# A change to a kernel

A Trainium2 kernel in raw Bass. Each change is traced through the code before it is run; then its result is given, and at the end why.

## The inputs

From the reference program:

~~~python
kernel_name = 'mk_adj_preln_d4_adj_r2_816b52'
~~~

The reference program's inputs, by name, type and shape:

~~~text
x: float32 [128, 64, 128]
adj: float32 [64, 64]
L0_gnn_W1: float32 [256, 128]
L0_gnn_b1: float32 [256]
L0_gnn_g1: float32 [256]
L0_gnn_be1: float32 [256]
L0_gnn_W2: float32 [128, 256]
L0_gnn_b2: float32 [128]
L0_gnn_g2: float32 [128]
L0_gnn_be2: float32 [128]
L1_gnn_Wg0: float32 [128, 128]
L1_gnn_bg0: float32 [128]
L1_gnn_Wg1: float32 [128, 128]
L1_gnn_bg1: float32 [128]
L1_gnn_Wih: float32 [4, 512, 128]
L1_gnn_Whh: float32 [4, 512, 128]
L1_gnn_bih: float32 [4, 512]
L1_gnn_bhh: float32 [4, 512]
L2_gnn_W1: float32 [128, 128]
L2_gnn_b1: float32 [128]
L2_gnn_W2: float32 [128, 128]
L2_gnn_b2: float32 [128]
L3_gnn_W1: float32 [128, 256]
L3_gnn_W2: float32 [256, 512]
L3_gnn_W3: float32 [512, 128]
~~~

## The kernel

This version passes the check below. Parts that the changes do not touch are left out, as marked.

~~~python
import itertools
from contextlib import ExitStack
import numpy as np
import concourse.bass as bass
from concourse import mybir
F32 = mybir.dt.float32
ALU = mybir.AluOpType
ACT = mybir.ActivationFunctionType
AX = mybir.AxisListType.X
P = 128
GRAPHS, NODES, D = 128, 64, 128
TOKENS = GRAPHS * NODES
TILES = TOKENS // P
CH = 512
TPC = CH // P
NK = 4
SG = NK * CH
ITER = TOKENS // SG
NCHUNK = TOKENS // CH
EPS = 1e-5
MAX_SKIP = 4
SET = SG // 2
# ... lines 23 to 28 left out
def constants():
# ... lines 30 to 41 left out
    t["grid"] = np.arange(M)[None, :] + 1 + M * (p // NODES)
# ... lines 43 to 45 left out
    t["half"] = np.full((P, 1), 0.5)
# ... lines 47 to 55 left out
    at, out = 0, {}
# ... lines 57 to 60 left out
class Steps:
    def __init__(self, before, names):
        self.before, self.names = before, names
    def at(self, i, name):
        return i * len(self.names) + (self.before + self.names.index(name) + 1)
# ... lines 66 to 68 left out
    def end(self):
        return self.before + ITER * len(self.names)
BEGUN = 1
LN = ["stats", "aggr", "shift"]
LNP = ["var", "rstd"]
WHOLE_LN = ["apart", "both", "sum", "square", "mean_sum", "minus_mean", "between", "var", "rstd", "shift"]
A_PE = Steps(BEGUN, ["agg", "w1"])
A_ACT = Steps(BEGUN, ["norm", "aggT", "y"])
A_DVE = Steps(BEGUN, ["stats"])
B_PE = Steps(A_PE.end, ["w2"])
B_ACT = Steps(A_ACT.end, ["bn_relu", "y"])
B_DVE = Steps(A_DVE.end, ["bn_stats"])
class Order:
    def __init__(self, before, steps):
        self.before, self.steps = before, steps
    def at(self, i, name):
        return self.before + self.steps.index((i, name)) + 1
    @property
    def end(self):
        return self.before + len(self.steps)
GRAPH = ["agg", "g0", "g1", "agg2"]
C_PE = Order(B_PE.end, [(0, n) for n in ["turn"] + GRAPH]
             + [(j, n) for i in range(ITER) for j, names in ((i + 1, ["turn"]), (i - 1, ["turn_h"]), (i + 1, GRAPH))
                if 0 <= j < ITER for n in names])
C_ACT = Order(B_ACT.end, [(i, n) for i in range(ITER) for n in ["bn", "norm", "aggT", "relu0", "g1T"] + ["h"] * (i > 0)])
C_DVE = Order(B_DVE.end, [(0, n) for n in ["add"] + LN + ["bias"]]
              + [(j, n) for i in range(ITER) for j, names in ((i + 1, ["add"]), (i - 1, ["add_h"]), (i + 1, ["bias"]))
                 if 0 <= j < ITER for n in names])
LN3 = [n + "3" for n in LN]
LNP3 = [n + "3" for n in LNP]
def two_layers(before, start, ahead, middle, last):
    steps = list(start)
    for i in range(ITER):
        steps += middle(i)
        if i + 2 < ITER:
            steps += ahead(i)
        else:
            steps += last(i)
    return Order(before, steps)
def of(i, *names):
    return [(i, n) for n in names]
D_PE = two_layers(C_PE.end, of(0, "agg", "turn_h", "w1") + of(1, "agg") + of(0, "w2", "back") + of(1, "w1", "w2", "back")
                  + of(0, "mix1"),
                  lambda i: of(i + 2, "agg") + of(i, "mix3") + of(i + 2, "w1", "w2", "back") + of(i + 1, "mix1"),
                  lambda i: of(i, "s1", "mix2", "s2a", "s2b", "s3"),
                  lambda i: of(i + 1, "mix1") * (i + 1 < ITER) + of(i, "mix3"))
D_ACT = two_layers(C_ACT.end, of(0, "norm") + of(1, "norm") + of(0, "aggT", "hid") + of(1, "aggT", "hid")
                   + of(0, "norm3", "mix1T"),
# ... lines 117 to 123 stand in the diff
                   lambda i: [],
                   lambda i: of(i + 1, *LN3, "half3") * (i + 1 < ITER) + of(i, "add3"))
A_POOL = Steps(BEGUN, WHOLE_LN)
C_POOL = Order(A_POOL.end, [(0, n) for n in LNP + ["h"]])
D_POOL = two_layers(C_POOL.end, of(0, *LNP3), lambda i: of(i + 2, *LNP) + of(i + 1, *LNP3), lambda i: [],
                    lambda i: of(i + 1, *LNP3) * (i + 1 < ITER))
LSTM = [(1, 0, 0), (1, 0, 1)] + [(p, s, 0) for p in range(2, MAX_SKIP + 1) for s in range(p)]
GATE = {"i": 0, "f": 1, "g": 2, "o": 3}
TASKS = {
    (0, 1, 1): ("turn", 0), (1, 0, 1): ("turn", 1), (1, 1, 1): ("turn", 2), (2, 0, 1): ("turn", 3),
    (2, 1, 1): ("turn_h", 0), (3, 0, 1): ("turn_h", 1), (3, 1, 0): ("turn_h", 2), (3, 1, 1): ("turn_h", 3),
# ... lines 135 to 137 left out
    (8, 0, 1): ("agg2", 0), (8, 1, 1): ("agg2", 1), (9, 0, 1): ("agg2", 2), (9, 1, 1): ("agg2", 3),
# ... lines 139 to 144 left out
DONE_BY = {"turn": "add", "turn_h": "add_h", "agg": "aggT", "g0": "relu0", "g1": "g1T", "agg2": "bias"}
def tasks(i, r, q):
    for part in range(2):
        if (r, q, part) in TASKS:
            name, k = TASKS[r, q, part]
            j = i - 1 if name == "turn_h" else i + 1
# ... lines 151 to 154 left out
def lstm_steps():
    pe, act, pool = [], [], []
    for r, (p, s, _) in enumerate(LSTM):
        pe += [f"{g}{r}" for g in gates(s)]
        act += [f"{g}{r}" for g in gates(s)] + [f"tanh{r}"]
        pool += [f"ig{r}"] + ([f"fc{r}", f"c{r}"] if s else []) + [f"h{r}"]
    return Steps(BEGUN, pe), Steps(BEGUN, act), Steps(BEGUN, pool)
R_PE, R_ACT, R_POOL = lstm_steps()
LAST_GATES = [f"{g}{len(LSTM) - 1}" for g in gates(1)[1:]]
L0_FIRST = NCHUNK + 3
AFTER_STATS = 5
# ... lines 166 to 184 stand in the diff
def lead_in(*names):
    return sorted((LEAD_IN[n][0] + LEAD_IN[n][1] * k, n, k) for n in names for k in range(NK))
FIRST_AV = 11.5
def build(nc, x_in, cst_in, w_in, adj_in, out):
    ctx = ExitStack()
    with ctx:
        def sb(name, shape):
            return ctx.enter_context(nc.sbuf_tensor(name, shape, F32))
        def sem(name):
            return ctx.enter_context(nc.semaphore(name))
        def sems(name, n):
            return [sem(f"{name}{k}") for k in range(n)]
# ... lines 197 to 204 left out
        X = sb("X", [P, TILES * D])
# ... lines 206 to 208 left out
        PS = ctx.enter_context(nc.psum_tensor("PS", [P, 8, 512], F32))
# ... lines 210 to 248 left out
        lnv = sb("lnv", [P, 3, NK * TPC])
        stats = sb("stats", [P, NK, TPC, 6])
        lnp = sb("lnp", [P, NK, 5, TPC])
        mv = sb("mv", [P, NK, TPC, 2])
        rstd = sb("rstd", [P, NK, TPC])
        shift = sb("shift", [P, NK, TPC])
        rstd3 = sb("rstd3", [P, NK, TPC])
        shift3 = sb("shift3", [P, NK, TPC])
        T0 = sb("T0", [P, NK, CH])
        T1 = sb("T1", [P, NK, 2 * CH])
        T3 = sb("T3", [P, NK, CH])
# ... lines 260 to 265 left out
        H0 = LAT[:, 6144:6144 + SG]
        H1 = sb("H1", [P, SG])
# ... lines 268 to 272 left out
        ld_cst, ld_w, ld_adj, st_out = sem("ld_cst"), sem("ld_w"), sem("ld_adj"), sem("st_out")
        ld_x = sems("ld_x", ITER)
        prep_dve, prep_pe = sem("prep_dve"), sem("prep_pe")
        hh_S, hh_x, hh_row, hh_v, hh_av = sem("hh_S"), sem("hh_x"), sem("hh_row"), sem("hh_v"), sem("hh_av")
        hh_upd = sem("hh_upd")
        hh_ops, grid_ops, twist_ops = sem("hh_ops"), sem("grid_ops"), sem("twist_ops")
        grid_cnt, grid_sum = sem("grid_cnt"), sem("grid_sum")
        bn1_ready, bn2_ready = sem("bn1_ready"), sem("bn2_ready")
        hidden_seen = sem("hidden_seen")
        bn_ops = sem("bn_ops")
        pe_done, act_done, dve_done = sems("pe_done", NK), sems("act_done", NK), sems("dve_done", NK)
        pool_done = sems("pool_done", NK)
        degree, degree_root, norm2, norm_root, hh_norm2, hh_norm, hh_rec = (
            sem(n) for n in ("degree", "degree_root", "norm2", "norm_root", "hh_norm2", "hh_norm", "hh_rec"))
# ... lines 287 to 293 stand in the diff
            return bass.ds(i * (NK * n) + k * n, n)
        def wT(name, p, g):
            a = woff[name][0] + (p - 1) * 512 + GATE[g] * P
            return wts[:, a:a + P]
        def lstm_in(buf, q, p, s, part):
            if p == 1:
                return buf[:, q * SET + part * 512:q * SET + (part + 1) * 512], 512
            nw = NODES // p
            v = buf[:, q * SET:(q + 1) * SET].rearrange("p (c n b) -> p c n b", c=2, b=SGR // 2)
            return v[:, :, s:s + p * (nw - 1) + 1:p, :], SGR * nw
        def by_tile_of_set(i, k):
            v = H(i)[:, (k // 2) * SET:(k // 2 + 1) * SET].rearrange("p (m b) -> p b m", b=SGR // 2)
            return v[:, (k % 2) * TPC:(k % 2 + 1) * TPC, :]
# ... lines 307 to 329 left out
        def half_of(k, side):
            return T1[:, k, side * CH:(side + 1) * CH]
        def graph_half(k, g, to, side):
            odd = k % 2
            there = PS[:, 2 * (k - odd + g) + side, odd * 256:(odd + 1) * 256]
            at = g ^ odd
            return by_graph(half_of(k, to))[:, :, at, :], there.rearrange("p (t n) -> p t n", t=TPC)
# ... lines 337 to 343 left out
        def _(sp):
# ... lines 345 to 347 left out
            sp.dma_start(X[:, 0:SG], x_in[:, 0:SG]).then_inc(ld_x[0], 16)
            sp.dma_start(wts[:, :], w_in).then_inc(ld_w, 16)
            for i in range(1, ITER):
                sp.dma_start(X[:, i * SG:(i + 1) * SG], x_in[:, i * SG:(i + 1) * SG]).then_inc(ld_x[i], 16)
            for i in range(ITER):
                for k in range(NK):
                    sp.wait_ge(dve_done[k], D_DVE.at(i, "add3"))
                    a = i * SG + k * CH
                    sp.dma_start(out[:, a:a + CH], X[:, a:a + CH]).then_inc(st_out, 16)
            sp.wait_ge(st_out, 16 * NCHUNK)
        @block.tensor
        def _(pe):
# ... lines 360 to 388 left out
            def eigen_products(lo):
                for k in range(lo, REFLECTIONS):
                    yield PACE_AV
# ... lines 392 to 396 left out
                for n in range(ROUNDS):
                    yield PACE_GRID[n]
# ... lines 399 to 404 left out
                yield PACE_TWIST
# ... lines 406 to 433 left out
            def agg(c):
                i, k = divmod(c, NK)
                pe.wait_ge(act_done[k], A_ACT.at(i, "norm"))
                if c >= 3:
                    pe.wait_ge(act_done[(c - 3) % NK], A_ACT.at((c - 3) // NK, "y"))
                for t in range(TPC):
                    j = mm(l0_banks(c)[:, 0, t * P:(t + 1) * P], T0[:, k, t * P:(t + 1) * P], BDHT[:, :])
                j.then_inc(pe_done[k], 1)
            def w1(c):
                i, k = divmod(c, NK)
                pe.wait_ge(act_done[k], A_ACT.at(i, "aggT"))
                for h in range(2):
                    j = mm(l0_banks(c)[:, h, :], W("w1T")[:, h * P:(h + 1) * P], T1[:, k, 0:CH])
                j.then_inc(pe_done[k], 1)
            def w2_halves(c):
                i, k = divmod(c, NK)
                pe.wait_ge(act_done[k], B_ACT.at(i, "bn_relu"))
                if c >= 6:
                    pe.wait_ge(act_done[(c - 6) % NK], B_ACT.at((c - 6) // NK, "y"))
                for h in range(2):
                    j = mm(PS[:, c % 6, :], W("w2T")[:, h * P:(h + 1) * P], T1[:, k, h * CH:(h + 1) * CH],
# ... lines 455 to 458 left out
            for r in range(REFLECTED):
# ... lines 460 to 467 left out
                elif is_chunk(2 * m):
                    second = itertools.chain(w2_halves(2 * m), w2_halves(2 * m + 1))
                    for _ in range(3 if m else 2):
# ... lines 471 to 474 left out
                for _ in second:
                    pass
            def tiles(b, k, lhs, rhs):
                for t in range(TPC):
                    j = mm(b[:, t * P:(t + 1) * P], lhs[:, t * P:(t + 1) * P], rhs)
                j.then_inc(pe_done[k], 1)
            pe.wait_ge(hh_S, REFLECTED + 1)
            old_row(eb(0)[:, (REFLECTED % 2) * NODES:], REFLECTED).then_inc(hh_row, 1)
            small = eigen_products(REFLECTED)
            next(small)
            clock, due = [0.0], [FIRST_AV]
            def send():
# ... lines 487 to 493 stand in the diff
                    there[i, k, name] = clock[0]
                while due[0] is not None and due[0] <= clock[0]:
                    send()
            PRODUCT = CH * 4 / 2400
            def product(j, name, k, o):
                if name == "turn":
                    pe.wait_ge(act_done[k], C_ACT.at(j, "bn"))
                    for t in range(TPC):
                        m = nc.tensor.transpose(o[:, t * P:(t + 1) * P], T1[:, k, t * P:(t + 1) * P], ident)
                    m.then_inc(pe_done[k], 1)
                elif name == "turn_h":
                    pe.wait_ge(pool_set[k // 2], R_POOL.start(j + 1))
                    for t in range(TPC):
                        m = nc.tensor.transpose(o[:, t * P:(t + 1) * P], by_tile_of_set(j, k)[:, t, :], ident)
                    m.then_inc(pe_done[k], 1)
                elif name == "agg":
                    pe.wait_ge(act_done[k], C_ACT.at(j, "norm"))
                    tiles(o, k, T0[:, k, :], BDP[:, :])
                elif name == "g0":
                    pe.wait_ge(act_done[k], C_ACT.at(j, "aggT"))
                    mm(o, W("wg0"), T1[:, k, 0:CH]).then_inc(pe_done[k], 1)
                elif name == "g1":
                    pe.wait_ge(act_done[k], C_ACT.at(j, "relu0"))
                    tiles(o, k, T0[:, k, :], W("wg1"))
                else:
                    pe.wait_ge(act_done[k], C_ACT.at(j, "g1T"))
                    tiles(o, k, T1[:, k, 0:CH], BDR[:, :])
                spend(0.5 if name in ("turn", "turn_h") else PRODUCT if name == "g0" else 0.98, j, k, name)
            held = [None]
            def task(j, name, k):
                if held[0]:
                    before, what, c = held[0]
                    if what in ("agg", "g0", "g1"):
                        pe.wait_ge(act_done[c], C_ACT.at(before, DONE_BY[what]))
                    else:
                        pe.wait_ge(dve_done[c], C_DVE.at(before, DONE_BY[what]))
                product(j, name, k, task_bank)
                held[0] = (j, name, k)
            def lstm(i):
                rank = [[], []]
                for r, (p, s, part) in enumerate(LSTM):
                    there[i, r, "round"] = clock[0]
                    for q in range(2):
                        x, n = lstm_in(H(i), q, p, s, part)
                        todo = {half: (j, name, k) for half, j, name, k in tasks(i, r, q)}
                        if r == 0:
                            for k in (2 * q, 2 * q + 1):
                                if i:
                                    pe.wait_ge(act_done[k], C_ACT.at(i, "h"))
# ... lines 543 to 546 left out
                        def input_part(g):
# ... lines 548 to 553 left out
                            G = PS[:, 3 * q + m % 3, 0:n]
# ... lines 555 to 560 left out
                        for at, g in enumerate(gates(s)):
                            if s:
                                G, _ = ahead[at] if at < 3 else input_part(g)
                                j = mm(G, wT("whhT", p, g), LB[:, q, HP, 0:n], start=False)
                            else:
                                _, j = input_part(g)
# ... lines 567 to 572 left out
            for at, name, k in lead_in("turn", *GRAPH):
                clock[0] = max(clock[0], at)
                if name == "agg":
                    if k == 0:
                        pe.wait_ge(prep_dve, PREP["biases"])
                    pe.wait_ge(dve_done[k], C_DVE.at(0, "add"))
# ... lines 579 to 581 left out
            while due[0] is not None:
                clock[0] = max(clock[0], due[0])
# ... lines 584 to 591 left out
            def nodes_of_two(k, buf, weights, side):
                for n, (t, odd) in enumerate(itertools.product(range(TPC), range(2))):
                    for cross in range(2):
                        for g in range(2):
# ... lines 596 to 599 left out
                            if n == 2 * TPC - 1 and cross and not g:
                                j.then_inc(pe_done[k], 1)
                j.then_inc(pe_done[k + 1], 1)
            def nodes_of_hidden(k):
                for t in range(TPC):
                    for c in range(2):
                        for cross in range(2):
                            for g in range(2):
                                f = g ^ cross
                                a, b = (c * TPC + t) * NODES, t * 256 + c * P + f * NODES
# ... lines 610 to 612 left out
            def l2_agg(i):
                for k in range(0, NK, 2):
                    for c in (k, k + 1):
                        pe.wait_ge(act_done[c], D_ACT.at(i, "norm"))
                        if i == 1:
                            pe.wait_ge(dve_done[c], D_DVE.at(0, "add_h"))
# ... lines 619 to 621 left out
                    nodes_of_two(k, T3 if i == 1 else T0, BDU, l2_side(i))
            def l2_w1(i):
                for k in range(NK):
                    for c in (k, k ^ 1):
                        pe.wait_ge(act_done[c], D_ACT.at(i, "aggT"))
                        pe.wait_ge(dve_done[c], D_DVE.at(i, "half"))
                    mm(l2_bank(i, k), W("l2w1"), half_of(k, l2_side(i))).then_inc(pe_done[k], 1)
            def l2_w2(i):
                for k in range(NK):
                    pe.wait_ge(act_done[k], D_ACT.at(i, "hid"))
                    tiles(l2_bank(i, k), k, T0[:, k, :], W("l2w2"))
            def l2_back(i):
                for k in range(0, NK, 2):
                    for c in (k, k + 1):
                        pe.wait_ge(dve_done[c], D_DVE.at(i, "o"))
                    back_of_two(k, BDUT, l2_side(i))
            def l3_mix1(i):
                for k in range(0, NK, 2):
                    for c in (k, k + 1):
                        pe.wait_ge(act_done[c], D_ACT.at(i, "norm3"))
                        if i == 0:
                            pe.wait_ge(dve_done[c], D_DVE.at(0, "add"))
                        elif mix1_side(i):
                            pe.wait_ge(dve_done[c], D_DVE.at(i - 1, "add3"))
                    nodes_of_two(k, T3, BDST, mix1_side(i))
            def l3_products(i):
                for k in range(NK):
                    for c in (k, k ^ 1):
                        pe.wait_ge(act_done[c], D_ACT.at(i, "mix1T"))
                        pe.wait_ge(dve_done[c], D_DVE.at(i, "half3"))
                    if i + 1 < ITER:
                        pe.wait_ge(dve_done[k], D_DVE.at(i + 1, "add"))
                    else:
                        pe.wait_ge(dve_done[k], D_DVE.at(i - 1, "add3"))
# ... lines 656 to 659 left out
                for k in range(NK):
                    pe.wait_ge(act_done[k], D_ACT.at(i, "relu1"))
                    nodes_of_hidden(k)
                for half, before in ((0, "mix2T"), (1, "relu2a")):
                    for k in range(NK):
                        pe.wait_ge(act_done[k], D_ACT.at(i, before))
# ... lines 666 to 671 left out
                for k in range(NK):
                    pe.wait_ge(act_done[k], D_ACT.at(i, "relu2b"))
                    for t in range(TPC):
                        for c in range(4):
                            j = mm(banks(k)[:, 1, t * P:(t + 1) * P], R2[:, k, c * CH + t * P:c * CH + (t + 1) * P],
                                   W("l3w3")[:, c * P:(c + 1) * P], start=(c == 0), stop=(c == 3))
                    j.then_inc(pe_done[k], 1)
            def l3_mix3(i):
                for k in range(0, NK, 2):
                    for c in (k, k + 1):
                        pe.wait_ge(act_done[c], D_ACT.at(i, "s3"))
                    back_of_two(k, BDST, 1)
            l2_agg(0)
            pe.wait_ge(dve_done[NK - 1], C_DVE.end)
            for k in range(NK):
                product(ITER - 1, "turn_h", k, odd_bank(k))
# ... lines 688 to 710 left out
        def _(act):
            begin(act, act_done, act_set)
            def copy(k, dst, src, before, fn=ACT.Copy, **kw):
                act.wait_ge(pe_done[k], before)
                nc.scalar.activation(dst, src, fn, **kw).then_inc(act_done[k], 1)
            def norm_tiles(i, k, name, before, free, to=T0, scale=rstd, shifted=shift, by=None):
                act.wait_ge((by or dve_done)[k], before)
                act.wait_ge(pe_done[k], free)
                for t in range(TPC):
                    a = i * SG + k * CH + t * P
                    j = nc.scalar.activation(to[:, k, t * P:(t + 1) * P], X[:, a:a + P], ACT.Relu,
                                             bias=shifted[:, k, t:t + 1], scale=scale[:, k, t:t + 1])
                j.then_inc(act_done[k], 1)
            act.wait_ge(ld_cst, 16)
            nc.scalar.activation(scratch[:, :], C("half"), ACT.Sigmoid)
            for n in range(L0_FIRST):
                if n == 2:
                    act.wait_ge(ld_w, 16)
                if is_chunk(n - 1):
                    i, k = divmod(n - 1, NK)
                    norm_tiles(i, k, "norm", A_POOL.at(i, "shift"), A_PE.start(i), by=pool_done)
                if is_chunk(n - 2):
                    i, k = divmod(n - 2, NK)
                    act.wait_ge(pe_done[k], A_PE.at(i, "w1"))
                    for h in range(2):
                        j = nc.scalar.activation(Y1[:, h, (n - 2) * CH:(n - 1) * CH], l0_banks(n - 2)[:, h, :],
                                                 ACT.Identity, bias=W("b1")[:, h:h + 1])
                    j.then_inc(act_done[k], 1)
                if is_chunk(n - 1):
                    i, k = divmod(n - 1, NK)
                    copy(k, T1[:, k, 0:CH], l0_banks(n - 1)[:, 0, :], A_PE.at(i, "agg"))
            act.wait_ge(bn1_ready, 1)
            for c in range(NCHUNK + 2):
                if is_chunk(c):
                    i, k = divmod(c, NK)
                    act.wait_ge(pe_done[k], B_PE.start(i))
                    for h in range(2):
                        j = nc.scalar.activation(T1[:, k, h * CH:(h + 1) * CH], Y1[:, h, c * CH:(c + 1) * CH],
                                                 ACT.Relu, bias=bnv[:, 6 + h:7 + h], scale=bnv[:, 4 + h:5 + h])
                    j.then_inc(act_done[k], 1)
                if is_chunk(c - 2):
                    i, k = divmod(c - 2, NK)
                    copy(k, Y2[:, (c - 2) * CH:(c - 1) * CH], PS[:, (c - 2) % 6, :], B_PE.at(i, "w2"), ACT.Identity,
                         bias=W("b2"))
            act.wait_ge(bn2_ready, 1)
            def bn(i, k):
                act.wait_ge(pe_done[k], B_PE.end if i == 0 else C_PE.at(i - 1, "agg2"))
                nc.scalar.activation(T1[:, k, 0:CH], Y2[:, i * SG + k * CH:i * SG + (k + 1) * CH], ACT.Identity,
                                     bias=bnv[:, 13:14], scale=bnv[:, 12:13]).then_inc(act_done[k], 1)
            def norm(i, k):
                if i:
                    act.wait_ge(ln_ready, i)
                    act.wait_ge(pe_done[k], C_PE.at(i - 1, "g1"))
                else:
                    act.wait_ge(dve_done[k], C_DVE.at(0, "shift"))
                for t in range(TPC):
                    a = i * SG + k * CH + t * P
                    j = nc.scalar.activation(T0[:, k, t * P:(t + 1) * P], X[:, a:a + P], ACT.Relu,
                                             bias=shift[:, k, t:t + 1], scale=rstd[:, k, t:t + 1])
                j.then_inc(act_done[k], 1)
            def after(i, name, k, b):
                if name in ("agg", "g1"):
                    copy(k, T1[:, k, 0:CH], b, C_PE.at(i, name))
                elif name == "g0":
                    copy(k, T0[:, k, :], b, C_PE.at(i, "g0"), ACT.Relu, bias=W("bg0"))
                elif name == "agg2":
                    act.wait_ge(dve_done[k], C_DVE.at(i, "bias"))
                    nc.scalar.activation(by_tile_of_set(i, k),
                                         T1[:, k, CH:2 * CH].rearrange("p (t m) -> p t m", t=TPC), ACT.Relu)\
                        .then_inc(act_done[k], 1)
            for at, name, k in lead_in("bn", "norm", "aggT", "relu0", "g1T"):
                if name == "bn":
                    bn(0, k)
                elif name == "norm":
                    norm(0, k)
                else:
                    after(0, {"aggT": "agg", "relu0": "g0", "g1T": "g1"}[name], k, l1_bank(k))
            for i in range(ITER):
                rank = [0, 0]
                late = []
                for r, (p, s, part) in enumerate(LSTM):
                    for q in range(2):
                        _, n = lstm_in(H(i), q, p, s, part)
                        act.wait_ge(pool_set[q], R_POOL.at(i, f"h{r - 1}") if r else R_POOL.start(i))
                        for at, g in enumerate(gates(s)):
# ... lines 796 to 802 left out
                            if at == 0:
                                for j, name, k in late:
                                    after(j, name, k, task_bank)
                                late = []
                            for half, j, name, k in tasks(i, r, q):
                                if name in ("agg", "g0", "g1") and at == (2 if half == 0 else len(gates(s)) - 1):
                                    after(j, name, k, task_bank)
                        late = [(j, name, k) for _, j, name, k in tasks(i, r, q) if name == "agg2"]
                        if i + 1 < ITER:
                            for k in SCALED.get((r, q), ()):
                                bn(i + 1, k)
                            for k in NORMED.get((r, q), ()):
# ... lines 815 to 822 stand in the diff
            def both(k):
                return banks(k).rearrange("p b n -> p (b n)")
            def agg_rows(i):
                for k in range(NK):
                    act.wait_ge(pe_done[k ^ 1], D_PE.at(i, "agg"))
                    copy(k, *graph_half(k, 0, l2_side(i), l2_side(i)), D_PE.at(i, "agg"))
            def hidden_rows(i):
                for k in range(NK):
                    copy(k, T0[:, k, :], l2_bank(i, k), D_PE.at(i, "w1"), ACT.Relu, bias=W("l2b1"))
            def norm3(i, k):
                norm_tiles(i, k, "norm3", D_DVE.at(i, "shift3"), D_PE.at(i - 1, "mix1") if i else D_PE.at(1, "agg"),
                           T3, rstd3, shift3)
# ... lines 835 to 845 left out
            for i in range(ITER):
# ... lines 847 to 850 left out
                for k in range(NK):
                    copy(k, R2[:, k, 0:1024], both(k), D_PE.at(i, "s2a"), ACT.Relu)
                    if i + 2 < ITER:
                        norm_tiles(i + 2, k, "norm", D_DVE.at(i + 2, "shift"), D_PE.at(i + 1, "w2"))
                for k in range(NK):
                    copy(k, R2[:, k, 1024:2048], both(k), D_PE.at(i, "s2b"), ACT.Relu)
                for k in range(NK):
                    copy(k, T1[:, k, CH:2 * CH], banks(k)[:, 1, :], D_PE.at(i, "s3"))
# ... lines 859 to 866 left out
        def _(pool):
            begin(pool, pool_done, pool_set)
            mh = C("minus_half")
            def root(ap, out=None, e=None):
                o = ap if out is None else out
                return nc.gpsimd.tensor_tensor(o, ap, mh[:, 0:1] if e is None else e, ALU.pow)
# ... lines 873 to 875 left out
            def layer_norm_roots(i, k, st, dst, sfx="", to=rstd):
                pool.wait_ge(dve_done[k], dst.at(i, "aggr" + sfx))
                nc.gpsimd.tensor_scalar(to[:, k, :], mv[:, k, :, 1], EPS, None, ALU.add).then_inc(pool_done[k], 1)
                pool.wait_ge(pool_done[k], st.at(i, "var" + sfx))
                nc.gpsimd.tensor_tensor(to[:, k, :], to[:, k, :], mh[:, 0:TPC], ALU.pow).then_inc(pool_done[k], 1)
            def whole_layer_norm(i, k):
# ... lines 882 to 884 left out
                even, odd, m2_even, m2_odd = (stats[:, k, :, n] for n in (1, 4, 2, 5))
                apart, mean2, m2, between, var = (lnp[:, k, n, :] for n in range(5))
                pool.wait_ge(dve_done[k], A_DVE.at(i, "stats"))
# ... lines 888 to 900 left out
                g.tensor_tensor(rstd[:, k, :], var, mh[:, 0:TPC], ALU.pow).then_inc(pool_done[k], 1)
                see("rstd")
                g.tensor_tensor(shift[:, k, :], mean2, rstd[:, k, :], ALU.mult).then_inc(pool_done[k], 1)
# ... lines 904 to 909 left out
            for r in range(REFLECTED):
                pool.wait_ge(hh_norm2, r + 1)
                root(sc[:, 36:37], sc[:, 3:4], C("half")).then_inc(hh_norm, 1)
# ... lines 913 to 920 left out
            for k in range(NK):
                layer_norm_roots(0, k, C_POOL, C_DVE)
            for k in range(NK):
                pool.wait_ge(dve_done[k], C_DVE.at(0, "bias"))
                nc.gpsimd.tensor_scalar(by_tile_of_set(0, k), T1[:, k, CH:2 * CH].rearrange("p (t m) -> p t m", t=TPC),
# ... lines 926 to 946 left out
            for i in range(ITER):
                if i > 0 and i + 1 < ITER:
                    for k in range(NK):
                        layer_norm_roots(i + 1, k, D_POOL, D_DVE)
                for k in range(NK):
                    layer_norm_roots(i, k, D_POOL, D_DVE, "3", rstd3)
        @block.vector
        def _(dve):
            begin(dve, dve_done)
# ... lines 956 to 959 left out
            def before_next():
                return l1_next[0] is not None and (taken[0] >= len(sent) or l1_next[0] <= sent[taken[0]])
            def busy(us):
                dclock[0] += us
# ... lines 964 to 1024 left out
            norm, sg, hd, nc_, guard, m_, y_, beta = (s1(n) for n in (3, 4, 7, 8, 9, 11, 14, 5))
# ... lines 1026 to 1038 left out
            def inverse_root(x, y, do, wait):
                do(v.tensor_scalar(y.bitcast(I32), x.bitcast(I32), 1, None, ALU.logical_shift_right))
                wait()
                do(v.tensor_scalar(y.bitcast(I32), y.bitcast(I32), -1.0, float(0x5F3759DF), ALU.mult, ALU.add))
                wait()
# ... lines 1044 to 1113 left out
            def reflection(k):
# ... lines 1115 to 1117 left out
                def aside():
                    behind = update(k - 1) if k > REFLECTED else iter(())
# ... lines 1120 to 1181 left out
            def tail():
# ... lines 1183 to 1213 left out
                for r in range(ROUNDS):
                    gop(v.memset(Z[:, HALF, :], 1.0))
                    gop(v.tensor_scalar(xn, C("grid" if r else "spread"), s1(2), s1(1), ALU.mult, ALU.add))
# ... lines 1217 to 1271 left out
                    half = NODES
# ... lines 1273 to 1447 left out
            def do(ins):
                ln[0] += 1
                ins.then_inc(ln_ops, 1)
            def wait():
                dve.wait_ge(ln_ops, ln[0])
            def moments():
                return (mv[:, :, :, n].rearrange("p k t -> p (k t)") for n in range(2))
            def norm_roots(do, wait, later, to=rstd):
                x, y, a = lnv[:, 0, :], lnv[:, 1, :], lnv[:, 2, :]
                _, var = moments()
                do(v.tensor_scalar(x, var, EPS, None, ALU.add))
                yield later()
                wait()
                do(v.tensor_scalar(y.bitcast(I32), x.bitcast(I32), -0.5, ROOT_MAGIC, ALU.mult, ALU.add))
                yield later()
                wait()
                for c, by in ((-ROOT_C, y), (ROOT_A, a)):
                    do(v.tensor_tensor(a, y, y, ALU.mult))
                    yield later()
                    wait()
                    do(v.tensor_tensor(a, a, x, ALU.mult))
                    yield later()
                    wait()
                    do(v.scalar_tensor_tensor(by, a, c, by, ALU.add, ALU.mult))
                    yield later()
                    wait()
                do(v.scalar_tensor_tensor(y, a, ROOT_B, y, ALU.add, ALU.mult))
                yield later()
                wait()
                do(v.tensor_scalar(to[:, :, :].rearrange("p k t -> p (k t)"), y, ROOT_SCALE, None, ALU.mult))
                yield later()
                wait()
            def layer_norms(i, at):
                def later():
                    busy(0.17)
                    at[0] += LN_STEP
                    return at[0]
                for k in range(NK):
                    dve.wait_ge(dve_done[k], C_DVE.at(i, "add"))
                    for t in range(TPC):
                        a = i * SG + k * CH + t * P
                        yield later()
                        do(v.bn_stats(stats[:, k, t, :], X[:, a:a + P]))
                yield later()
                wait()
                for k in range(NK):
                    for t in range(TPC):
                        yield later()
                        do(v.bn_aggr(mv[:, k, t, :], stats[:, k, t, :]))
                yield later()
                wait()
                dve.wait_ge(act_done[NK - 1], C_ACT.at(i - 1, "norm"))
                mean, _ = moments()
                yield from norm_roots(do, wait, later)
                v.scalar_tensor_tensor(shift[:, :, :].rearrange("p k t -> p (k t)"), mean, -1.0,
                                       rstd[:, :, :].rearrange("p k t -> p (k t)"), ALU.mult, ALU.mult)\
                    .then_inc(ln_ready, 1)
            def stats_of(i, k, st, sfx=""):
                for t in range(TPC):
                    a = i * SG + k * CH + t * P
                    j = v.bn_stats(stats[:, k, t, :], X[:, a:a + P])
                    if t < TPC - 1:
                        yield
                j.then_inc(dve_done[k], 1)
                yield
                dve.wait_ge(dve_done[k], st.at(i, "stats" + sfx))
                for t in range(TPC):
                    j = v.bn_aggr(mv[:, k, t, :], stats[:, k, t, :])
                    if t < TPC - 1:
                        yield
                j.then_inc(dve_done[k], 1)
                yield
            def shift_of(i, k, pst, sfx="", scale=rstd, to=shift):
                dve.wait_ge(pool_done[k], pst.at(i, "rstd" + sfx))
                v.scalar_tensor_tensor(to[:, k, :], mv[:, k, :, 0], -1.0, scale[:, k, :], ALU.mult, ALU.mult)\
                    .then_inc(dve_done[k], 1)
            def l0_first(n):
                def hidden_stats(h):
                    c = n - 3
                    dve.wait_ge(act_done[c % NK], A_ACT.at(c // NK, "y"))
                    v.bn_stats(ST1[:, h, c, :], Y1[:, h, c * CH:(c + 1) * CH]).then_inc(hidden_seen, 1)
# ... lines 1529 to 1531 left out
                if is_chunk(n):
# ... lines 1533 to 1535 left out
                    if i:
                        dve.wait_ge(act_done[k], A_ACT.at(i - 1, "norm"))
                    for t in range(TPC):
                        a = i * SG + k * CH + t * P
                        j = v.bn_stats(stats[:, k, t, :], X[:, a:a + P])
                        if t == TPC - 1:
                            j.then_inc(dve_done[k], 1)
                        yield
                for _ in range(AFTER_STATS):
# ... lines 1545 to 1548 left out
            def l0_second(m):
                for c in (2 * m - 2, 2 * m - 1):
                    if is_chunk(c):
                        i, k = divmod(c, NK)
                        dve.wait_ge(act_done[k], B_ACT.at(i, "y"))
                        v.bn_stats(ST2[:, c, :], Y2[:, c * CH:(c + 1) * CH]).then_inc(dve_done[k], 1)
# ... lines 1555 to 1561 left out
            def bn_scales(st, groups, g, be, at, ready, roots):
                for c in range(groups):
                    v.bn_aggr(b1(at + 2 * c, 2), st(c)).then_inc(bn_var, 1)
                    yield
                for _ in range(3):
# ... lines 1567 to 1580 left out
            def hidden_scales():
                dve.wait_ge(hidden_seen, 2 * NCHUNK)
                yield from bn_scales(lambda c: ST1[:, c, :, :].rearrange("p n s -> p (n s)"), 2, W("g1"), W("be1"), 0,
                                     bn1_ready, 2)
            def out_scales():
                for k in range(NK):
                    dve.wait_ge(dve_done[k], B_DVE.end)
                yield from bn_scales(lambda c: ST2[:, :, :].rearrange("p n s -> p (n s)"), 1, W("g2"), W("be2"), 10,
                                     bn2_ready, 4)
            for r in range(REFLECTED):
# ... lines 1591 to 1605 left out
                for _ in beside:
                    pass
            four = [P, TPC, P]
            def by_tile(ap):
                return ap.rearrange("p (t n) -> p t n", t=TPC)
            def add_to_state(k, i, before):
                dve.wait_ge(pe_done[k], before)
                v.tensor_tensor(X[:, chunk_cols(i, k)], X[:, chunk_cols(i, k)], bank(k), ALU.add)\
                    .then_inc(dve_done[k], 1)
            def merged(one, other):
                a, b = next(one, None), next(other, None)
                while a is not None or b is not None:
                    if b is None or (a is not None and a <= b):
                        yield a
                        a = next(one, None)
                    else:
                        yield b
                        b = next(other, None)
            def l1_instructions():
                def adds(i, name, j):
# ... lines 1626 to 1658 stand in the diff
                    dve.wait_ge(dve_done[k], C_DVE.at(0, "add"))
                    for _ in stats_of(0, k, C_DVE):
                        pass
                    busy(1.9)
                for at, name, k in lead_in("add", "shift", "bias"):
                    if name == "add":
                        yield max(at, there[0, k, "turn"])
                        first_add(k)
                    elif name == "shift":
                        yield at
                        shift_of(0, k, C_POOL)
                    else:
                        yield max(at, there[0, k, "agg2"])
                        bias(0, k)
                for i in range(ITER):
                    if i + 1 < ITER:
                        yield from adds(i, "turn", i + 1)
                    behind = adds(i, "turn_h", i - 1) if i else iter(())
                    if i + 1 < ITER:
# ... lines 1678 to 1685 stand in the diff
                v.tensor_tensor(x, x, src, ALU.add).then_inc(dve_done[k], 1)
            l1[0] = l1_instructions()
            l1_next[0] = next(l1[0])
            dclock[0] = BEGINS
            first_row(REFLECTED)
            for k in range(REFLECTED, REFLECTIONS):
                reflection(k)
            tail()
            assert taken[0] == len(sent)
            for _ in l1[0]:
                pass
# ... lines 1697 to 1719 left out
            def other_half(i, k, name, to, side):
                for c in (k, k ^ 1):
                    dve.wait_ge(pe_done[c], D_PE.at(i, name))
                v.tensor_copy(*graph_half(k, 1, to, side)).then_inc(dve_done[k], 1)
# ... lines 1724 to 1726 left out
            def l2_out(i, k):
                dve.wait_ge(pe_done[k], D_PE.at(i, "w2"))
                v.tensor_tensor(by_tile(half_of(k, l2_side(i))), by_tile(l2_bank(i, k)),
                                W("l2b2row").unsqueeze(1).broadcast_to(four), ALU.add).then_inc(dve_done[k], 1)
            def l2_add(i, k):
                add(i, k, l2_bank(i, k), D_PE.at(i, "back"))
            def l2_norm(i):
                for k in range(NK):
                    dve.wait_ge(act_done[k], D_ACT.at(i - 2, "norm"))
                    for _ in stats_of(i, k, D_DVE, ""):
# ... lines 1737 to 1740 left out
            def l3_stats(i, k):
                dve.wait_ge(dve_done[k], D_DVE.at(i, "add"))
                dve.wait_ge(act_done[k], D_ACT.at(i - 1, "norm3") if i else D_ACT.at(1, "norm"))
                for _ in stats_of(i, k, D_DVE, "3"):
                    pass
            def l3_shift(i, k):
                shift_of(i, k, D_POOL, "3", rstd3, shift3)
# ... lines 1748 to 1765 left out
            for k in range(NK):
                add(ITER - 1, k, odd_bank(k), D_PE.at(0, "turn_h"))
# ... lines 1768 to 1800 left out
def kernel(x, adj, **w):
    import concourse.bacc as bacc
    from concourse.bass_utils import run_bass_kernel_spmd
# ... lines 1804 to 1836 left out
~~~

## The check

Each version is built for the chip and then run in the instruction-level simulator with its race detector on. The run must end, and the outputs must be finite and agree with the reference within bounds. A version can fail by a data race, a semaphore race, a deadlock, NaN or inf, wrong values, a read of memory that it has not written, or a refusal by the build. The simulator fills memory that was never written with NaN and refuses most reads of bytes that still belong to an earlier tile.

## Change 1, to the kernel above

~~~diff
--- before.py
+++ after.py
@@ -117,7 +117,7 @@
                    lambda i: of(i + 1, "norm3") + of(i + 2, "aggT", "hid") + of(i + 1, "mix1T"),
                    lambda i: of(i, "relu1", "mix2T", "relu2a") + of(i + 2, "norm") * (i + 2 < ITER) + of(i, "relu2b", "s3"),
                    lambda i: of(i + 1, "norm3", "mix1T") * (i + 1 < ITER))
-D_DVE = two_layers(C_DVE.end, of(0, *LN) + of(1, *LN) + of(0, "half", "add_h") + of(1, "half") + of(0, "o", "add", *LN3)
+D_DVE = two_layers(C_DVE.end, of(0, "half", "add_h") + of(1, "half") + of(0, "o", "add", *LN3)
                    + of(1, "o", "add") + of(0, "half3"),
                    lambda i: of(i + 2, *LN) + of(i + 1, *LN3) + of(i + 2, "half") + of(i, "add3") + of(i + 2, "o", "add")
                    + of(i + 1, "half3"),
@@ -166,19 +166,20 @@
 L0_SECOND = NCHUNK // 2 + 1
 REFLECTED = L0_FIRST + L0_SECOND
 PACE = 3.6
-PACE_AV = 6.7
-PACE_GRID = [48.0, 35.0]
-PACE_TWIST = 38.0
+PACE_AV = 6.4
+PACE_GRID = [49.0, 41.5]
+PACE_TWIST = 33.0
 PACE_SCAN = 14.0
 PACE_LAST = 8.0
 SMALL = 0.45
-DVE_STEP = {"reflect": 0.24, "grid": 0.16, "twist": 0.27, "tail": 0.21}
-SLOWED = 1.08
+DVE_STEP = {"reflect": 0.23, "grid": 0.16, "twist": 0.27, "tail": 0.21}
+SLOWED = 1.04
 ROUND_TRIP = 0.8
 BEGINS = 0.5
 PASS = [0.45, 0.45, 0.45]
 QUARTER = NODES // 4
 LN_STEP = 0.42
+NORM_BESIDE, NORM_LASTS, LAST_NORMS = 1.0, 20.0, 16.0
 LEAD_IN = {"bn": (0.0, 0.75), "turn": (1.0, 0.75), "add": (2.0, 2.0), "shift": (5.4, 2.0), "norm": (5.6, 2.0),
            "agg": (7.4, 2.2), "aggT": (8.6, 2.3), "g0": (9.4, 2.4), "relu0": (10.5, 2.5), "g1": (11.3, 2.6),
            "g1T": (12.5, 2.6), "agg2": (13.3, 2.6), "bias": (14.5, 2.6)}
@@ -287,7 +288,7 @@
         passed = sem("passed")
         bn_var, bn_root = sem("bn_var"), sem("bn_root")
         pe_set, act_set, pool_set = sems("pe_set", 2), sems("act_set", 2), sems("pool_set", 2)
-        ln_ops, ln_ready = sem("ln_ops"), sem("ln_ready")
+        ln_ops, ln_ready, last_norms = sem("ln_ops"), sem("ln_ready"), sem("last_norms")
         sent, there = [], {}
         block = ctx.enter_context(nc.Block())
         def chunk_cols(i, k, n=CH):
@@ -487,7 +488,12 @@
                 pace = next(small, None)
                 sent.append(clock[0])
                 clock[0] += SMALL
+                if pace is not None and beside_norm():
+                    pace += NORM_BESIDE
                 due[0] = None if pace is None else max(due[0], clock[0] - 1.0) + pace
+            def beside_norm():
+                return any((j, 1, "turn") in there and clock[0] < there.get((j, NK - 1, "turn"), clock[0]) + NORM_LASTS
+                           for j in range(1, ITER))
             def spend(us, i=None, k=None, name=None):
                 clock[0] += us * SLOWED
                 if name:
@@ -815,8 +821,8 @@
                                 norm(i + 1, k)
                         else:
                             for j, k in LAST_NORMED.get((r, q), ()):
-                                norm_tiles(j, k, "norm", D_DVE.at(j, "shift"), C_PE.at(ITER - 1, "agg2"),
-                                           *((T3, rstd3, shift3) if j else (T0, rstd, shift)))
+                                norm_tiles(j, k, "norm", j * NK + k + 1, C_PE.at(ITER - 1, "agg2"),
+                                           *((T3, rstd3, shift3) if j else (T0, rstd, shift)), by=[last_norms] * NK)
                         act.wait_ge(pool_set[q], R_POOL.at(i, f"c{r}" if s else f"ig{r}"))
                         nc.scalar.activation(LB[:, q, I_, 0:n], LB[:, q, CELL, 0:n], ACT.Tanh).then_inc(act_set[q], 1)
                 assert not late
@@ -1626,33 +1632,41 @@
                     for k in range(NK):
                         yield there[j, k, name]
                         add(j, k, task_bank, C_PE.at(j, name))
-                        busy(0.68)
+                        busy(0.62)
                 def bias(i, k):
                     dve.wait_ge(pe_done[k], C_PE.at(i, "agg2"))
                     v.tensor_tensor(by_tile(T1[:, k, CH:2 * CH]), by_tile(task_bank if i else l1_bank(k)),
                                     RB1[:, :].unsqueeze(1).broadcast_to(four), ALU.add).then_inc(dve_done[k], 1)
-                    busy(0.68)
+                    busy(0.62)
                 def biases(i):
                     for k in range(NK):
                         yield there[i, k, "agg2"]
                         bias(i, k)
                 def last_stats():
-                    at = [there[ITER - 2, NK - 1, "turn_h"]]
+                    at = [there[ITER - 1, NK - 1, "agg2"] + LAST_NORMS]
                     def later():
                         busy(0.2)
                         at[0] += LN_STEP
                         return at[0]
+                    for k in range(NK):
+                        dve.wait_ge(act_done[k], C_ACT.at(ITER - 1, "norm"))
                     for j, scale, to in ((0, rstd, shift), (1, rstd3, shift3)):
                         for k in range(NK):
-                            dve.wait_ge(act_done[k], C_ACT.at(ITER - 1, "norm"))
-                            for _ in stats_of(j, k, D_DVE, ""):
+                            dve.wait_ge(dve_done[k], C_DVE.at(j, "add_h"))
+                            for t in range(TPC):
+                                a = j * SG + k * CH + t * P
+                                do(v.bn_stats(stats[:, k, t, :], X[:, a:a + P]))
                                 yield later()
+                        wait()
                         for k in range(NK):
-                            dve.wait_ge(dve_done[k], D_DVE.at(j, "aggr"))
+                            for t in range(TPC):
+                                do(v.bn_aggr(mv[:, k, t, :], stats[:, k, t, :]))
+                                yield later()
+                        wait()
                         yield from norm_roots(do, wait, later, scale)
                         for k in range(NK):
                             v.scalar_tensor_tensor(to[:, k, :], mv[:, k, :, 0], -1.0, scale[:, k, :], ALU.mult, ALU.mult)\
-                                .then_inc(dve_done[k], 1)
+                                .then_inc(last_norms, 1)
                             yield later()
                 def first_add(k):
                     add(0, k, l1_bank(k), C_PE.at(0, "turn"))
@@ -1678,8 +1692,7 @@
                         yield from merged(layer_norms(i + 1, [there[i + 1, NK - 1, "turn"]]), behind)
                         yield from biases(i + 1)
                     else:
-                        yield from behind
-                        yield from last_stats()
+                        yield from merged(last_stats(), behind)
             def add(i, k, src, before):
                 dve.wait_ge(pe_done[k], before)
                 x = X[:, i * SG + k * CH:i * SG + (k + 1) * CH]
~~~

### Trace

1. The hunks in order.
 - `D_DVE` loses `of(0, *LN) + of(1, *LN)`: six `dve_done[k]` counts per k at the head of phase D.
 - Pacing constants change (`PACE_*`, `DVE_STEP`, `SLOWED`) and `NORM_BESIDE, NORM_LASTS, LAST_NORMS` appear. They only steer issue order while the program is built.
 - A semaphore `last_norms` is added.
 - `send()` stretches `pace` through `beside_norm()`.
 - The ACT use of `LAST_NORMED` waits on `last_norms` instead of `dve_done`.
 - `busy(0.68)` becomes `busy(0.62)`; `last_stats` is rewritten over `stats`, `mv`, `lnv`, `rstd`, `shift`, `rstd3`, `shift3`, with `ln_ops` and `last_norms`.
 - The final turn merges `last_stats()` with `behind`.

2. Sizes: TOKENS = 8192, SG = 2048, ITER = 4, NK = 4, TPC = 4. `there`, `clock` and `due` are Python values. `beside_norm` is defined after `send`, but its calls come only after both definitions in the same function. `any(...)` guards with `(j, 1, "turn") in there` and uses `there.get(..., clock[0])`, so no key is missing. No chip operand comes from this hunk.

3. Do the `dve_done` counts still match `D_DVE`? Old `stats_of(j, k, D_DVE, "")` gave two counts and the old shift one, for j = 0, 1: six per k, the six removed. New `last_stats` sends `bn_stats` and `bn_aggr` through `do`, which increments `ln_ops`, and the shifts increment `last_norms`. It adds nothing to `dve_done`. In `C_DVE` the last entry is (2,"add_h"), after (3,"add"), (1,"add_h"), (3,"bias"). `behind` = `adds(3, "turn_h", 2)` supplies it, so `C_DVE.end` is met by that add and `half` of 0 is then `C_DVE.end + 1`. The counts agree.

4. Does anyone still look up a removed name? Printed uses of `D_DVE.at(j, "shift")` for j = 0, 1 were in the `LAST_NORMED` line, now replaced. `norm_tiles(i + 2, ...)` asks for 2 and 3, which stay. Pool `layer_norm_roots(i + 1, k, D_POOL, D_DVE)` runs for i = 1, 2, asking `aggr` of 2 and 3. `l3_stats` uses the "3" names. `D_DVE.at(0, "add_h")` still exists. None is lost among printed lines.

5. ACT's new wait: `j * NK + k + 1`. DVE increments in order j = 0, k = 0..3 (values 1..4), then j = 1 (5..8). For j = 0, k = 0 the value is 1, for j = 0, k = 3 it is 4, for j = 1, k = 3 it is 8. One engine increments, in queue order; the Trainium skill's PSUM page calls the VectorE queue strict FIFO. Value n therefore means the first n shift writes are complete. The argument list is `to, scale, shifted` from the unpacked tuple, then `by=[last_norms] * NK`; `(by or dve_done)[k]` yields `last_norms`. No other printed line increments it, so no different increment can meet the wait.

6. Read-after-write inside `last_stats`. The Trainium skill's VectorE page warns that DRAIN does not make a same-engine read-after-write safe. Sixteen `bn_stats`, then `wait()` on `ln_ops`, sixteen `bn_aggr`, `wait()`, then `norm_roots`, which waits after each of its operations, including the last write of `to`. The shift reads `mv` and `scale`, both behind waits. `X` of j: `dve.wait_ge(dve_done[k], C_DVE.at(j, "add_h"))` precedes each k. Those adds belong to i = 1 and i = 2 and are already issued. Interleaved `add(2, k, ...)` writes `X` of 2 only. `ln[0]` is counted only in `do`, so waits stay exact under merging.

7. Write-after-read: does j = 1 overwrite something live? `stats` of j = 0 is read by `bn_aggr`, waited for. `mv` is read by the j = 0 shifts without `ln_ops`, and overwritten by j = 1 `bn_aggr`. Between them stand sixteen `bn_stats` on the same FIFO engine and a wait for the last of those. The shifts come earlier in that queue, so their reads precede the write. `lnv` is covered by waits. `rstd` and `shift` had last been read by ACT `norm(3, k)`; the four `act_done[k] >= C_ACT.at(3, "norm")` now stand at the start, before any write. For `rstd3` and `shift3` no earlier printed reader in this phase exists. No open pair.

8. Later overwrites in phase D. `l2_norm(2)` waits for `D_ACT.at(0, "norm")` and `l3_stats(0)` for `D_ACT.at(1, "norm")`. Those ACT steps themselves waited on `last_norms`, so Pool's write of `rstd3` after `aggr3`, and DVE's of `mv`, follow the last reads. ACT's read of `X` is ordered too, since the DVE waited on `add_h` before issuing the statistics behind `last_norms`.

9. Does the merge stall DVE? `merged` calls `next(one)` at once, so the four ACT waits and the first `bn_stats` run directly after `bias(3, 3)`. That bias waited for `agg2` of 3, which for its chunk rests on `norm(3)`. PE's `agg` in `product` waits on `C_ACT.at(j, "norm")` per k, so all four norms precede the four biases. `add_h` of 0 is long done. The stall closes.

10. Can issue order deadlock? ACT at a `LAST_NORMED` place holds up the LSTM until DVE issues the shifts; DVE takes them only when their time is no later than the next `sent` entry. If a later `sent`, blocked behind the LSTM, had a smaller time, a cycle would form. Old start: `there[2, 3, "turn_h"]`, near rounds 2 to 3 of turn 3. New start: `there[3, 3, "agg2"] + 16`, with `agg2` at round 9 of turn 2, so about the opening of turn 3, which looks earlier. The number of yields is about 44 per j at 0.42, roughly 18 each, as before. The start moves earlier against unchanged `LAST_NORMED` places, which are left out.

11. The same question for `layer_norms`: `SLOWED` falls by 4 %, so PE's model clock gains less between `turn` and `agg`, while the norm still spans about 44 × 0.42 = 18.5. From turn 3 at (2,0), round 2's second half costs about 3 and round 3 about 15, plus sends: near 20 by round 4. That is a modest margin. `NORM_BESIDE` spaces sends out there by 1.0 each, leaving fewer to stand ahead. `NORMED` and lines 135 to 137 are left out, so this margin is not settled by print; no printed line shows it crossed.

12. Weighing. Counts, waits and hazards close in steps 3 to 9. The riskiest new access is j = 1's `bn_aggr` over `mv` after the j = 0 shifts, closed by FIFO order and the `wait()` after the sixteen `bn_stats`. What remains is a possible ordering deadlock from the pacing, with no printed evidence. The forecast is that the run ends and agrees with the reference.

Verdict before the run: it passes the check (chance of passing: 77 in 100).

### Result

The version passed the check. It also gave the right result on a Trainium2 chip.

## Why change 1 passed

A near version deadlocked:

~~~text
DeadlockException: Deadlock detected!
simulate(): machine quiescent with 62 timeline(s) still parked — deadlock:
  core 0 I-10836: parked on SemWait { wait: SyncWait { sync_type: semaphore, id: 133, ant_name: Some("dve_done0"), wait_mode: sem_ge_imm, wait_value: Some(24), wait_reg: None }, receive_overhead_ns: 7 }
  core 0 I-1742: parked on SemWait { wait: SyncWait { sync_type: semaphore, id: 108, ant_name: Some("prep_dve"), wait_mode: sem_ge_imm, wait_value: Some(104), wait_reg: None }, receive_overhead_ns: 29 }
[cut]
~~~

From that version to this one:

~~~diff
--- before.py
+++ after.py
@@ -118,5 +118,5 @@
                    lambda i: of(i, "relu1", "mix2T", "relu2a") + of(i + 2, "norm") * (i + 2 < ITER) + of(i, "relu2b", "s3"),
                    lambda i: of(i + 1, "norm3", "mix1T") * (i + 1 < ITER))
-D_DVE = two_layers(C_DVE.end, of(0, *LN) + of(1, *LN) + of(0, "half", "add_h") + of(1, "half") + of(0, "o", "add", *LN3)
+D_DVE = two_layers(C_DVE.end, of(0, "half", "add_h") + of(1, "half") + of(0, "o", "add", *LN3)
                    + of(1, "o", "add") + of(0, "half3"),
                    lambda i: of(i + 2, *LN) + of(i + 1, *LN3) + of(i + 2, "half") + of(i, "add3") + of(i + 2, "o", "add")
@@ -289,5 +289,5 @@
         bn_var, bn_root = sem("bn_var"), sem("bn_root")
         pe_set, act_set, pool_set = sems("pe_set", 2), sems("act_set", 2), sems("pool_set", 2)
-        ln_ops, ln_ready = sem("ln_ops"), sem("ln_ready")
+        ln_ops, ln_ready, last_norms = sem("ln_ops"), sem("ln_ready"), sem("last_norms")
         sent, there = [], {}
         block = ctx.enter_context(nc.Block())
@@ -822,6 +822,6 @@
                         else:
                             for j, k in LAST_NORMED.get((r, q), ()):
-                                norm_tiles(j, k, "norm", D_DVE.at(j, "shift"), C_PE.at(ITER - 1, "agg2"),
-                                           *((T3, rstd3, shift3) if j else (T0, rstd, shift)))
+                                norm_tiles(j, k, "norm", j * NK + k + 1, C_PE.at(ITER - 1, "agg2"),
+                                           *((T3, rstd3, shift3) if j else (T0, rstd, shift)), by=[last_norms] * NK)
                         act.wait_ge(pool_set[q], R_POOL.at(i, f"c{r}" if s else f"ig{r}"))
                         nc.scalar.activation(LB[:, q, I_, 0:n], LB[:, q, CELL, 0:n], ACT.Tanh).then_inc(act_set[q], 1)
@@ -1649,15 +1649,23 @@
                         at[0] += LN_STEP
                         return at[0]
+                    for k in range(NK):
+                        dve.wait_ge(act_done[k], C_ACT.at(ITER - 1, "norm"))
                     for j, scale, to in ((0, rstd, shift), (1, rstd3, shift3)):
                         for k in range(NK):
-                            dve.wait_ge(act_done[k], C_ACT.at(ITER - 1, "norm"))
-                            for _ in stats_of(j, k, D_DVE, ""):
+                            dve.wait_ge(dve_done[k], C_DVE.at(j, "add_h"))
+                            for t in range(TPC):
+                                a = j * SG + k * CH + t * P
+                                do(v.bn_stats(stats[:, k, t, :], X[:, a:a + P]))
                                 yield later()
+                        wait()
                         for k in range(NK):
-                            dve.wait_ge(dve_done[k], D_DVE.at(j, "aggr"))
+                            for t in range(TPC):
+                                do(v.bn_aggr(mv[:, k, t, :], stats[:, k, t, :]))
+                                yield later()
+                        wait()
                         yield from norm_roots(do, wait, later, scale)
                         for k in range(NK):
                             v.scalar_tensor_tensor(to[:, k, :], mv[:, k, :, 0], -1.0, scale[:, k, :], ALU.mult, ALU.mult)\
-                                .then_inc(dve_done[k], 1)
+                                .then_inc(last_norms, 1)
                             yield later()
                 def first_add(k):
~~~

The merge was the place most likely to break: `yield from merged(last_stats(), behind)` lets the statistics issue before the `add_h` of 2, on the same engine. It holds because the statistics no longer count on `dve_done`. `do(v.bn_stats(...))` and `do(v.bn_aggr(...))` count on `ln_ops`, whose `wait()` names only instructions already issued, and the shifts count on `last_norms`.

The near version kept `stats_of(j, k, D_DVE, "")` under the merge. Recounted, `dve_done[0]` is 1 after the start, 5 after A, 9 after B, and `C_DVE` has 14 entries, so `C_DVE.end` is 23. `D_DVE.at(0, "stats")` is 24, the parked value on `dve_done0`. With `add_h` of 2 still unissued, the count is 22, and the statistics bring it to 23. The missing increment stands behind the wait in the same queue. The message does not name the engine, but 24 is the position of `(0, "stats")` alone, and among the printed lines only `stats_of` on DVE waits for it. The `prep_dve` wait is likely a consequence.

In the kernel before the change, `yield from behind` ended before `yield from last_stats()`, so 23 was reached first. The rule comes from the code: `Order.at` is a position in a fixed list, valid only if increments come in that order.

The trace in hindsight. Step 3 decided it: the new `last_stats` "adds nothing to `dve_done`"; step 6 adds that `ln_ops` waits "stay exact under merging". Neither names the danger those lines remove, position counts broken by interleaving.

One false step. Step 10 says "about 44 per j" and "roughly 18 each": it is 16 + 16 + 10 + 4 = 46, or 19.32 at 0.42. The old form also had 46, so "as before" is right; 44 fits `layer_norms` in step 11.

Steps 10 and 11 rested on left-out lines: the places in `LAST_NORMED` and `NORMED`, and time estimates of 3, 15 and 20 that were guesses. The pass settles their deadlock doubt for this build, and the chip run gave the right result.

To carry over. When a change interleaves two instruction streams that increment one semaphore, check whether any wait uses a fixed position in the old order; an engine can then wait on its own unissued increment. Recount the waited value with the later stream absent.
